# A change to a kernel

A Trainium2 kernel in raw Bass. Each change is traced through the code before it is run; then its result is given, and at the end why.

## The inputs

From the reference program:

~~~python
kernel_name = 'mk_flamingo_gated_d2_seqx_r4_2b5f93'
~~~

The reference program's inputs, by name, type and shape:

~~~text
x: float32 [4, 512, 512]
fside_BxS2xS2_0: float32 [4, 512, 512]
ctx_1024: float32 [4, 512, 256]
g_xattn: float32 [2]
g_ffn: float32 [2]
L0_ffn_w_up: float32 [1024, 512]
L0_ffn_w_down: float32 [512, 1024]
L1_xattn_Wq: float32 [128, 256]
L1_xattn_bq: float32 [128]
L1_xattn_Wk: float32 [128, 256]
L1_xattn_bk: float32 [128]
L1_ffn_w_norm: float32 [512]
L1_ffn_w_router: float32 [512, 32]
L1_ffn_w_gate: float32 [32, 512, 352]
L1_ffn_w_up: float32 [32, 512, 352]
L1_ffn_w_down: float32 [32, 352, 512]
L1_ffn_sw_gate: float32 [512, 1408]
L1_ffn_sw_up: float32 [512, 1408]
L1_ffn_sw_down: float32 [1408, 512]
L1_ffn_w_shared_gate: float32 [512, 1]
~~~

## The kernel

This version passes the check below. Parts that the changes do not touch are left out, as marked.

~~~python
from contextlib import ExitStack
import concourse.bass as bass
from concourse import mybir
F32 = mybir.dt.float32
BF16 = mybir.dt.bfloat16
F16 = mybir.dt.float16
U32 = mybir.dt.uint32
ALU = mybir.AluOpType
ACT = mybir.ActivationFunctionType
AX = mybir.AxisListType
P = 128
BATCH, SEQ, D = 4, 512, 512
TPB = SEQ // P
NT = BATCH * TPB
DC = D // P
IA = 256
IB = 1024
IBC = IB // P
HC = IBC // 2
CTX = 256
CC = CTX // P
E, TOPK, F, CAP = 32, 4, 352, 256
FS = 1408
FSC = FS // P
SHARED_PIECES = ([(1, j, j + 1, FS) for j in range(DC)] + [(2, 0, 3, D), (2, 3, 6, D), (2, 6, 9, D), (2, 9, 11, D)]
                 + [(0, 0, 2, FS), (0, 2, 4, FS)])
LATE = 8
PIECES_OF = [range(0, 3), range(3, 5), range(5, 7), range(7, LATE)]
FCH = [(0, 128), (128, 128), (256, 96)]
SLOTS = E * CAP
MAGIC = 12582912.0
TAB = 3 * P + E + 1 + NT * TOPK + 1
TINY = 1e-6
WS = 64.0
RS = 2.0 ** -9
TERMS = [(0, 0), (1, 0), (0, 1)]
def flamingo_block(nc, x, fside, ctx, g_xattn, g_ffn, wupT, wdownT, WqT, bq, WkT, bk, w_norm, w_router,
                   w_gate, w_up, w_down, sw_gate, sw_up, sw_down, w_sgate, ctxT, const_tab, const_had, out):
    dispatched = nc.dram_tensor("dispatched_rows", [SLOTS + NT * P * TOPK, 2 * D], F16, kind="Internal").ap()
    shared_pairs = [nc.dram_tensor(f"shared_pairs{w}", [P, 2 * DC * FS], F16, kind="Internal").ap() for w in range(3)]
    expert_out = nc.dram_tensor("expert_rows", [SLOTS, D], F32, kind="Internal").ap()
    with ExitStack() as stack:
        def sb(name, shape, dt):
            return stack.enter_context(nc.sbuf_tensor(name, shape, dt))
        def sem(name):
            return stack.enter_context(nc.semaphore(name))
        X = sb("X", [P, NT * D], F32)
# ... lines 48 to 54 left out
        arena = sb("arena", [P, 27072], F32)
        small = sb("small", [P, 640], F32)
        small_u = sb("small_u", [P, 2 * NT * TOPK], U32)
        def part(at, n):
            return arena[:, at:at + n]
# ... lines 60 to 66 left out
        XR = rows_mem[:, :].bitcast(F16).rearrange("p (t c) -> p t c", t=NT)
        XRT = rowsT_mem[:, :].bitcast(F16).rearrange("p (a j t) -> p a j t", a=2, j=DC)
        had = rowsT_mem[:, 0:IBC * IB // 2].bitcast(F16)
        cursor = [0]
        def scal(n):
            cursor[0] += n
            assert cursor[0] <= 640
            return small[:, cursor[0] - n:cursor[0]]
        banks = stack.enter_context(nc.psum_tensor("banks", [P, 8 * 512], F32))
# ... lines 76 to 81 left out
        ident_ready = sem("ident_ready")
        passed = {n: sem("passed_" + n) for n in ("pe", "act", "dve", "pool", "sp")}
        tanh_ready = sem("tanh_ready")
        var_ready = sem("var_ready")
# ... lines 86 to 111 left out
        b_lo = sem("b_lo")
        b_sqhi = sem("b_sqhi")
        b_sqlo = sem("b_sqlo")
        wb_tot = sem("wb_tot")
        b_xn = sem("b_xn")
# ... lines 117 to 124 left out
        b_up = sem("b_up")
        b_relu = sem("b_relu")
        b_squared = sem("b_squared")
        b_sq = sem("b_sq")
        b_down = sem("b_down")
        b_done = sem("b_done")
        wc_in = sem("wc_in")
        ctxT_in = sem("ctxT_in")
# ... lines 133 to 196 left out
        def wait(eng, who, signal, value):
            eng.wait_ge(signal, value)
            eng.sem_inc(passed[who], 1)
        def xtile(T):
            return X[:, bass.ds(T * D, D)] if not isinstance(T, int) else X[:, T * D:(T + 1) * D]
        ROT = [2, 3, 6, 7]
        gates = scal(4)
# ... lines 204 to 228 left out
        bias_qk = scal(2)
        sgate = scal(NT)
        sg_e = scal(NT)
        choice_w = scal(NT * TOPK)
        rmax = scal(NT)
        rsum = scal(NT)
        phalf = scal(4)
        mhalf4 = scal(4)
        scatter_at = small_u[:, 0:NT * TOPK]
        gather_at = small_u[:, NT * TOPK:2 * NT * TOPK]
        fs_buf = [part(2048 * s, 2048).rearrange("p (t c) -> p t c", t=TPB) for s in range(2)]
        cx_buf = [part(4096 + 1024 * s, 1024).rearrange("p (t c) -> p t c", t=TPB) for s in range(2)]
        xnA = part(6144, 2048).rearrange("p (t c) -> p t c", t=TPB)
        scaled = part(8192, 4096).rearrange("p (t c) -> p t c", t=8)
        intsT = part(14336, 2048).bitcast(BF16).rearrange("p (j t) -> p j t", j=DC)
        hA = part(16384, 2048).rearrange("p (t c) -> p t c", t=TPB)
        actA = part(18432, 1024).rearrange("p (t c) -> p t c", t=TPB)
        fold = part(19456, 1024).rearrange("p (w k c) -> p w k c", w=2, k=1)
        wupR = rows_mem[:, 0:DC * IB]
        wdownR = rows_mem[:, DC * IB:DC * IB + IBC * D]
        wupQ = part(22464, 2048).bitcast(BF16).rearrange("p (j o) -> p j o", j=DC)
        wdownQ = part(24512, 2048).bitcast(BF16).rearrange("p (j o) -> p j o", j=IBC)
        zero = part(26560, 512)
        xnB = part(0, 2048).rearrange("p (t c) -> p t c", t=TPB)
        xn16 = part(2048, 2048).bitcast(F16).rearrange("p (t c) -> p t c", t=TPB)
        xnT16 = part(4096, 1024).bitcast(F16).rearrange("p (s c) -> p s c", s=2)
        magB = part(5120, 2048).rearrange("p (s c) -> p s c", s=2)
        qBT = part(8192, 1024).bitcast(BF16).rearrange("p (j t) -> p j t", j=DC)
        sq16 = part(9216, 4096).bitcast(F16).rearrange("p (a h k t) -> p a h k t", a=2, h=2, k=HC)
        reluB = part(13312, 1024).rearrange("p (s c) -> p s c", s=2)
        sqB = part(16384, 512)
        keepB = part(18432, 2048).rearrange("p (k c) -> p k c", k=HC)
        sumdiff = [part(at, 1024).rearrange("p (h c) -> p h c", h=2) for at in (14336, 20480)]
        q2T = part(15360, 1024).bitcast(BF16).rearrange("p (s k t) -> p s k t", s=2, k=IBC)
        scrB = rowsT_mem[:, IBC * IB // 2:]
        ctT = part(16896, 1024).rearrange("p (k n) -> p k n", k=CC)
        wqk = part(17920, 512).rearrange("p (w k d) -> p w k d", w=2, k=CC)
        qk = part(4096, 1024).rearrange("p (w n) -> p w n", w=2)
        prob = part(18432, 2048).rearrange("p (t n) -> p t n", t=TPB)
        probT = part(20480, 2048).rearrange("p (j n) -> p j n", j=TPB)
        xnC = part(0, 2048).rearrange("p (t c) -> p t c", t=TPB)
        xnCT = part(2048, 2048).rearrange("p (j n) -> p j n", j=DC)
        SWN = DC * FS
        sw16 = [part(SWN * w, SWN).bitcast(F16).rearrange("p (a n) -> p a n", a=2) for w in range(3)]
        swg = sw16[0].rearrange("p a (j f) -> p a j f", j=DC)
        swu = sw16[1].rearrange("p a (j f) -> p a j f", j=DC)
        swd = sw16[2].rearrange("p a (j h) -> p a j h", j=FSC)
        stage = [rows_mem[:, 5120 + 1536 * (n % 2):6656 + 1536 * (n % 2)] if n < LATE else
                 part(16896 + SWN // 2 * (n % 2), SWN // 2) for n in range(len(SHARED_PIECES))]
        hS = part(16896, FSC * SEQ).bitcast(F16).rearrange("p (a j t) -> p a j t", a=2, j=FSC)
        siluS = part(22528, 1024).rearrange("p (s c) -> p s c", s=2)
        normw = part(22528, 512)
        wrt = part(23040, DC * (E + 1)).rearrange("p (j e) -> p j e", j=DC)
        wrt16 = part(23172, DC * (E + 1)).bitcast(F16).rearrange("p (a j e) -> p a j e", a=2, j=DC)
        xnD = part(23320, 2048).rearrange("p (t c) -> p t c", t=TPB)
        xrD = part(25400, 1024).rearrange("p (s c) -> p s c", s=2)
        rt32 = part(23552, 512).rearrange("p (t e) -> p t e", e=E)
        rt16 = [part(24064 + 256 * i, 256).bitcast(F16).rearrange("p (t e) -> p t e", e=E) for i in range(8)]
        top_v = part(26112, NT * 8).rearrange("p (t k) -> p t k", k=8)
        top_i = part(26240, NT * 8).bitcast(U32).rearrange("p (t k) -> p t k", k=8)
        top_f = part(26368, NT * 8).rearrange("p (t k) -> p t k", k=8)
        rcol = [part(26496 + NT * TOPK * i, NT * TOPK).rearrange("p (t k) -> p t k", k=TOPK) for i in range(7)]
        EG, ED = DC * F, 3 * D
# ... lines 292 to 297 left out
        GU_PIECES = [(0, EG, P), (EG, EG, P)]
        DN_PIECES = [(2 * EG, 2 * D, P), (2 * EG + 2 * D, D, F - 2 * P)]
# ... lines 300 to 314 left out
        EARLY = BATCH - 1
        block = stack.enter_context(nc.Block())
        @block.sync
        def _(sp):
# ... lines 319 to 331 left out
            sp.dma_start(wupR.rearrange("p (j o) -> p j o", j=DC),
                         wupT.rearrange("(j p) o -> p j o", p=P)).then_inc(wb_in, 16)
            sp.dma_start(wdownR.rearrange("p (j o) -> p j o", j=IBC),
                         wdownT.rearrange("(j p) o -> p j o", p=P)).then_inc(wb_in, 16)
            sp.dma_start(had, const_had).then_inc(had_in, 16)
# ... lines 337 to 347 left out
            def load_piece(n):
                src, j0, j1, w0 = SHARED_PIECES[n]
                if n >= 2:
                    sp.wait_ge(sw_lo, n - 1)
                sp.dma_start(stage[n][:, 0:(j1 - j0) * w0].rearrange("p (j f) -> p j f", f=w0),
                             (sw_gate, sw_up, sw_down)[src][j0 * P:j1 * P, :].rearrange("(j p) f -> p j f", p=P)
                             ).then_inc(shared_in[n % 2], 16)
# ... lines 355 to 371 left out
            def load_gate_up(e, s):
                for n, w in enumerate((w_gate, w_up)):
                    sp.dma_start(eraw[s][:, EG * n:EG * (n + 1)].rearrange("p (j f) -> p j f", j=DC),
                                 w[bass.ds(e, 1), :, :].rearrange("a (j p) f -> p (a j) f", p=P)).then_inc(gu_in[s], 16)
            def load_down(e, s):
                sp.dma_start(eraw[s][:, 2 * EG:2 * EG + 2 * D].rearrange("p (j h) -> p j h", j=2),
                             w_down[bass.ds(e, 1), 0:2 * P, :].rearrange("a (j p) h -> p (a j) h", p=P)).then_inc(dn_in[s], 16)
                sp.dma_start(eraw[s][0:F - 2 * P, 2 * EG + 2 * D:],
                             w_down[bass.ds(e, 1), 2 * P:F, :].rearrange("a p h -> p (a h)")).then_inc(dn_in[s], 16)
            def load_rows(e, s):
                sp.dma_start(erow[s], dispatched[bass.ds(e * CAP, CAP), :].rearrange("(c p) h -> p c h", p=P)).then_inc(er_in[s], 16)
            def store_expert(e, s):
                wait(sp, "sp", e_y, 2 * e + 4)
                sp.dma_start(expert_out[bass.ds(e * CAP, CAP), :].rearrange("(c p) h -> p c h", p=P), ey[s]).then_inc(y_out[s], 16)
# ... lines 386 to 399 left out
            def expert_dma(e, s, last):
                wait(sp, "sp", e_rowsT, 2 * e + 2)
                load_rows(e + 2, s)
                if not last:
                    wait(sp, "sp", gu_lo, 2 * e + 4)
                    load_gate_up(e + 3, 1 - s)
                wait(sp, "sp", dn_lo, 2 * e + 2)
                load_down(e + 2, s)
            expert_dma(0, 0, False)
            def two_experts(i):
                expert_dma(2 * i + 1, 1, False)
                store_expert(2 * i, 0)
                expert_dma(2 * i + 2, 0, False)
                store_expert(2 * i + 1, 1)
            with sp.Fori(0, 2 * DC) as i:
                two_experts(i)
                for w, back in enumerate((gate_back, up_back)):
                    sp.dma_start(back[:, bass.ds(i, 1), :], shared_pairs[w].rearrange("p (n f) -> p n f", f=FS)[:, bass.ds(i, 1), :]
                                 ).then_inc(pairs_back[0], 16)
            with sp.Fori(2 * DC, (E - 4) // 2) as i:
                two_experts(i)
            expert_dma(E - 3, 1, True)
            for e in range(E - 4, E):
                store_expert(e, e % 2)
            sp.wait_ge(y_out[0], 16 * (E // 2) + 16)
            sp.wait_ge(y_out[1], 16 * (E // 2) + 16)
            sp.dma_start(swd2, shared_pairs[2].rearrange("p (a j h) -> p a j h", a=2, j=FSC)).then_inc(pairs_back[1], 16)
            for T in range(NT):
                sp.wait_ge(combined, TOPK * (T + 1))
                if T >= TPB * EARLY:
                    sp.wait_ge(s_added, T + TPB + 1)
                sp.dma_start(out[T // TPB, (T % TPB) * P:(T % TPB + 1) * P, :], xtile(T)).then_inc(final_out, 16)
            sp.wait_ge(final_out, 16 * NT)
        @block.gpsimd
        def _(pool):
            pool.memset(zero, 0.0).then_inc(zeroed, 1)
            pool.memset(phalf, 0.5).then_inc(zeroed, 1)
            pool.memset(mhalf4, -0.5).then_inc(zeroed, 1)
            pool.wait_ge(zeroed, 3)
            def invroot(seq):
                wait(pool, "pool", var_ready, seq + 1)
                pool.tensor_tensor(rstd, veps, mhalf4, ALU.pow).then_inc(root_ready, 1)
            def root_of_ratio(q, n):
                wait(pool, "pool", q_ratio, q + 1)
                pool.tensor_tensor(root[:, 0:n], ratio[:, 0:n], phalf[:, 0:n], ALU.pow).then_inc(q_root, 1)
            invroot(0)
            with pool.Fori(0, BATCH - 1) as b:
                root_of_ratio(2 * b, DC)
                invroot(b + 1)
                root_of_ratio(2 * b + 1, CC)
            root_of_ratio(2 * BATCH - 2, DC)
            root_of_ratio(2 * BATCH - 1, CC)
            with pool.Fori(BATCH, 2 * BATCH + 2) as seq:
                invroot(seq)
            def row_roots(b, seq):
                invroot(seq)
                wait(pool, "pool", ms_ready, b + 1)
                pool.tensor_tensor(rms, ms, mhalf4, ALU.pow).then_inc(rms_ready, 1)
            with pool.Fori(0, BATCH - 2) as b:
                row_roots(b, 2 * BATCH + 2 * b + 2)
                invroot(2 * BATCH + 2 * b + 3)
            for b in (BATCH - 2, BATCH - 1):
                row_roots(b, 3 * BATCH + b)
            pool.wait_ge(r_index, 1)
            pool.wait_ge(rows_cleared, 16)
            for T in range(NT):
                for k in range(TOPK):
                    c = T * TOPK + k
                    pool.indirect_dma_start(
                        out=dispatched, out_offset=bass.IndirectOffsetOnAxis(ap=scatter_at[:, c:c + 1], axis=0),
                        in_=XR[:, T, :], in_offset=None).then_inc(scattered, 16)
            pool.wait_ge(y_out[0], 16 * (E // 2) + 16)
            pool.wait_ge(y_out[1], 16 * (E // 2) + 16)
            for T in range(NT):
                for k in range(TOPK):
                    c = T * TOPK + k
                    if c >= 4:
                        pool.wait_ge(combined, c - 3)
                    pool.indirect_dma_start(
                        out=grow[c % 4], out_offset=None, in_=expert_out,
                        in_offset=bass.IndirectOffsetOnAxis(ap=gather_at[:, c:c + 1], axis=0)).then_inc(gathered[c % 4], 16)
        @block.scalar
        def _(act):
# ... lines 483 to 487 left out
            def scale_rows(q, C, t):
                wait(act, "act", q_inv, 2 * q + t // 4 + 1)
                act.activation(scaled[:, t, 0:C], scaled[:, t, 0:C], ACT.Identity, bias=magic,
                               scale=rowinv[:, t:t + 1]).then_inc(q_magic, 1)
            def copy_ints(q, C, nk, t):
                wait(act, "act", q_intT, 8 * q + t + 1)
                act.activation(intsT[:, 0:nk, t * P:(t + 1) * P],
                               bank[4 + t % 2][:, 0:C].rearrange("p (j t) -> p j t", j=nk),
                               ACT.Identity, bias=unmagic, scale=1.0).then_inc(q_lhs, 1)
            def stage_a_act(b):
                for r in range(2):
                    C = D if r == 0 else CTX
# ... lines 500 to 518 left out
            for w, raw in enumerate((wupR, wdownR)):
                act.activation(scrB, raw, ACT.Abs, accum_out=wsum[:, w:w + 1]).then_inc(wb_sum, 1)
                act.drain()
            with act.Fori(1, BATCH - 1) as b:
                stage_a_act(b)
            act.wait_ge(wb_scale, 1)
# ... lines 525 to 527 left out
            def high_parts(b):
                for t in range(TPB):
                    wait(act, "act", b_xn, TPB * b + t + 1)
                    act.activation(xn16[:, t, 0:D], xnB[:, t, :], ACT.Copy).then_inc(b_hi, 1)
            def copy_rows(b, t):
                wait(act, "act", b_xnT, TPB * b + t + 1)
                act.activation(xnT16[:, t % 2, :], bankh[t % 2], ACT.Copy).then_inc(b_xnTs, 1)
            def magic_1(b, t):
                wait(act, "act", b_inv, 2 * TPB * b + t + 1)
                act.activation(magB[:, t % 2, 0:D], bank[ROT[t]][:, :], ACT.Identity, bias=magic,
                               scale=bs[:, 8 * t + 1:8 * t + 2]).then_inc(b_magic, 1)
            def copy_ints_1(b, t):
                wait(act, "act", b_intT, 2 * TPB * b + t + 1)
                act.activation(qBT[:, :, t * P:(t + 1) * P],
                               bank[4 + t % 2][:, :].rearrange("p (j t) -> p j t", j=DC), ACT.Identity, bias=unmagic,
                               scale=1.0).then_inc(b_q, 1)
            def magic_2(b, t):
                wait(act, "act", b_inv, 2 * TPB * b + TPB + t + 1)
                act.activation(magB[:, t % 2, :], banks[:, 1024 * (t % 2):1024 * (t % 2 + 1)],
                               ACT.Identity, bias=magic, scale=bs[:, 8 * t + 4:8 * t + 5]).then_inc(b_magic, 1)
            def copy_ints_2(b, t):
                wait(act, "act", b_intT, 2 * TPB * b + TPB + t + 1)
                act.activation(q2T[:, t % 2, :, :], banks[:, 2048:3072].rearrange("p (k t) -> p k t", k=IBC),
                               ACT.Identity, bias=unmagic, scale=1.0).then_inc(b_q, 1)
            def square_high(b, p):
                wait(act, "act", b_sq, HC * b + p + 1)
                act.activation(sq16[:, 0, :, p, :], sumdiff[p % 2], ACT.Copy).then_inc(b_sqhi, 1)
            def stage_b_act(b, more):
                copy_rows(b, 2)
# ... lines 557 to 564 left out
                copy_ints_1(b, 3)
                for c in range(IBC):
                    wait(act, "act", b_up, IBC * b + c + 1)
                    if c >= 2:
                        wait(act, "act", b_squared, IBC * b + c - 1)
                    act.activation(reluB[:, c % 2, :], bank[6 + c % 2][:, :], ACT.Relu, scale=RS).then_inc(b_relu, 1)
                    if c > HC:
                        square_high(b, c - HC - 1)
                square_high(b, HC - 1)
                magic_2(b, 0)
                if more:
# ... lines 576 to 586 left out
            copy_rows(0, 1)
            with act.Fori(0, BATCH - 1) as b:
                stage_b_act(b, True)
            stage_b_act(BATCH - 1, False)
            def rows_high(T):
                act.wait_ge(d_xr, T + 1)
                act.activation(XR[:, T, 0:D], xrD[:, T % 2, :], ACT.Copy).then_inc(d_hi, 1)
            def rows_T(T):
                act.wait_ge(d_xrT, T + 1)
                act.activation(XRT[:, :, :, T * P:(T + 1) * P].rearrange("p a j t -> p (a j) t"),
                               bankh[6 + T % 2].rearrange("p (j t) -> p j t", t=P), ACT.Copy).then_inc(d_xT, 1)
            def shared_high(n):
                src, j0, j1, w0 = SHARED_PIECES[n]
                act.wait_ge(shared_in[n % 2], 16 * (n // 2 + 1))
                act.activation(sw16[src][:, 0, j0 * w0:j1 * w0], stage[n][:, 0:(j1 - j0) * w0], ACT.Copy,
                               scale=WS).then_inc(sw_hi, 1)
# ... lines 603 to 644 left out
            def shared_act(b, first, silu=siluS, h=hS):
                for c in range(FSC):
                    wait(act, "act", s_gu, FSC * b + c + 1)
                    wait(act, "act", s_h, FSC * b + c + 1)
                    act.activation(silu[:, c % 2, :], bank[4 + 2 * (c % 2)][:, :], ACT.Silu,
                                   scale=1.0 / WS).then_inc(s_silu, 1)
                    wait(act, "act", s_mul, FSC * b + c + 3)
                    act.activation(h[:, 0, c, :], silu[:, c % 2, :], ACT.Copy).then_inc(s_hi, 1)
                    if first and c == 0:
                        act.wait_ge(r_shift, 1)
                        act.activation(rt32, rt32, ACT.Exp, scale=1.0 / WS).then_inc(r_exp, 1)
# ... lines 656 to 658 left out
            def split_high(s, piece, signal):
                c0, cn, pn = piece
                act.activation(ew16[s][0:pn, 0, c0:c0 + cn], eraw[s][0:pn, c0:c0 + cn], ACT.Copy, scale=WS).then_inc(signal, 1)
            def copy_rowsT(e, s):
                for a in range(2):
                    wait(act, "act", e_rowsT, 2 * e + a + 1)
                    act.activation(erT[s][:, a, :, :], bankh[a].rearrange("p (j t) -> p j t", j=DC),
                                   ACT.Copy).then_inc(e_xT, 1)
# ... lines 667 to 696 left out
        def _(pe):
            pe.wait_ge(const_in, 80)
            pe.wait_ge(ident_ready, 1)
            def spread(dst, col, n):
                for j in range(n):
                    last = pe.matmul(dst[:, j * P:(j + 1) * P], col[:, j:j + 1].to_broadcast([P, P]), ident,
                                     start=True, stop=True)
                return last
            def stage_a_pe(b):
                for r in range(2):
                    C = D if r == 0 else CTX
# ... lines 708 to 727 left out
                    for t in range(TPB):
                        if t >= 2:
                            wait(pe, "pe", a_h if r == 0 else a_out, TPB * b + t - 1)
                        for j in range(nk):
                            last = pe.matmul(bank[6 + t % 2][:, :], intsT[:, j, t * P:(t + 1) * P],
# ... lines 733 to 740 left out
            def rows_in(b, t):
                wait(pe, "pe", b_lo, TPB * b + t + 1)
                for j in range(2 * DC):
                    last = pe.transpose(bankh[t % 2][:, j * P:(j + 1) * P], xn16[:, t, j * P:(j + 1) * P], identh[:, :])
                last.then_inc(b_xnT, 1)
            def rotate_1(b, t):
                wait(pe, "pe", b_xnTs, TPB * b + t + 1)
                for j in range(2 * DC):
                    last = pe.matmul(bank[ROT[t]][:, :], xnT16[:, t % 2, j * P:(j + 1) * P],
                                     had[:, (j % DC) * IB:(j % DC) * IB + D], start=(j == 0), stop=(j == 2 * DC - 1))
                last.then_inc(b_rot, 1)
            def ints_1(b, t):
                wait(pe, "pe", b_magic, 2 * TPB * b + t + 1)
                for j in range(DC):
                    last = pe.transpose(bank[4 + t % 2][:, j * P:(j + 1) * P], magB[:, t % 2, j * P:(j + 1) * P], ident)
                last.then_inc(b_intT, 1)
            def rotate_2_part(t, h, a, k):
                return pe.matmul(bank[2 * (t % 2) + h][:, :], sq16[:, a, h, k, t * P:(t + 1) * P],
                                 had[:, k * IB:k * IB + 512], start=(a == 0 and k == 0), stop=(a == 1 and k == HC - 1))
            def ints_2(b, t):
                wait(pe, "pe", b_magic, 2 * TPB * b + TPB + t + 1)
                for k in range(IBC):
                    last = pe.transpose(banks[:, 2048 + k * P:2048 + (k + 1) * P], magB[:, t % 2, k * P:(k + 1) * P], ident)
                last.then_inc(b_intT, 1)
            def rotate_2(b, t):
                for h in range(2):
                    for a in range(2):
                        if h == 1 and a == 1:
                            ints_2(b, t - 1)
                        for k in range(HC):
                            last = rotate_2_part(t, h, a, k)
                last.then_inc(b_rot, 1)
            def down_b(b, t):
                wait(pe, "pe", b_q, 2 * TPB * b + TPB + t + 1)
                if t >= 2:
                    wait(pe, "pe", b_done, TPB * b + t - 1)
                for k in range(IBC):
                    last = pe.matmul(bank[6 + t % 2][:, :], q2T[:, t % 2, k, :], wdownQ[:, k, :],
                                     start=(k == 0), stop=(k == IBC - 1))
                last.then_inc(b_down, 1)
            def stage_b_pe(b, more):
# ... lines 782 to 793 left out
                for c in range(IBC):
                    if c >= 2:
                        wait(pe, "pe", b_relu, IBC * b + c - 1)
                    for j in range(DC):
                        last = pe.matmul(bank[6 + c % 2][:, :], wupQ[:, j, c * P:(c + 1) * P], qBT[:, j, :],
                                         start=(j == 0), stop=(j == DC - 1))
                    last.then_inc(b_up, 1)
                for p in range(HC):
                    wait(pe, "pe", b_sqlo, HC * b + p + 1)
                    for h in range(2):
                        for a in range(2):
# ... lines 805 to 825 left out
            def rows_D(T):
                pe.wait_ge(d_lo, T + 1)
                if T >= 2:
                    pe.wait_ge(d_xT, T - 1)
                for j in range(2 * DC):
                    last = pe.transpose(bankh[6 + T % 2][:, j * P:(j + 1) * P], XR[:, T, j * P:(j + 1) * P], identh[:, :])
                last.then_inc(d_xrT, 1)
            def router(T):
                at = (T % 8) * (E + 1)
                for n, (xp, wp) in enumerate(TERMS):
                    for j in range(DC):
                        last = pe.matmul(bank[2 + T // 8][:, at:at + E + 1], XRT[:, xp, j, T * P:(T + 1) * P],
                                         wrt16[:, wp, j, :], start=(n == 0 and j == 0), stop=(n == 2 and j == DC - 1))
                if T == NT - 1:
                    last.then_inc(d_logit, 1)
# ... lines 841 to 923 left out
            def rows_transpose(s):
                for a in range(2):
                    for j in range(DC):
                        for c in range(2):
                            last = pe.transpose(bankh[a][:, j * CAP + c * P:j * CAP + (c + 1) * P],
                                                erow[s][:, c, a * D + j * P:a * D + (j + 1) * P], identh[:, :])
                    last.then_inc(e_rowsT, 1)
# ... lines 931 to 945 left out
            def down(e, s):
                wait(pe, "pe", e_h, 3 * e + 3)
                wait(pe, "pe", dn_lo, 2 * e + 2)
                for t in range(2):
                    wait(pe, "pe", e_y, 2 * e + t + 1)
                    for c, (f0, fn) in enumerate(FCH):
                        for n, (hp, wp) in enumerate(TERMS):
                            last = pe.matmul(bank[5 + t][:, :], eh[s][0:fn, hp, c, t * P:(t + 1) * P],
                                             ewd[s][0:fn, wp, c, :], start=(n == 0 and c == 0), stop=(n == 2 and c == 2))
                    last.then_inc(e_down, 1)
# ... lines 956 to 958 left out
            gate_up(0, 0, 16)
            with pe.Fori(0, E // 2 - 1) as i:
                gate_up(2 * i + 1, 1, 16 * i + 32)
                down(2 * i, 0)
# ... lines 963 to 972 left out
        def _(dve):
# ... lines 974 to 989 left out
            def statistics(b):
                for t in range(TPB):
                    dve.bn_stats(bn[:, 6 * t:6 * t + 6], xtile(TPB * b + t))
                dve.drain()
                for t in range(TPB):
                    dve.bn_aggr(mv[:, 2 * t:2 * t + 2], bn[:, 6 * t:6 * t + 6])
                dve.drain()
                dve.tensor_scalar(veps, mv.rearrange("p (t k) -> p t k", k=2)[:, :, 1], 1e-5, None,
                                  ALU.add).then_inc(var_ready, 1)
            def centre(seq, b, dst, signal):
                wait(dve, "dve", root_ready, seq + 1)
                for t in range(TPB):
                    last = dve.tensor_scalar(dst[:, t, :], xtile(TPB * b + t), mv[:, 2 * t:2 * t + 1],
                                             rstd[:, t:t + 1], ALU.subtract, ALU.mult)
                    if signal is not None:
                        last.then_inc(signal, 1)
                dve.drain()
            def layernorm(seq, b, dst, signal):
                statistics(b)
                centre(seq, b, dst, signal)
            def column_maxima(src, w, C):
                dve.tensor_reduce(fold[:, w, 0, 0:C], src.rearrange("p t c -> p c t"), AX.X, ALU.max,
                                  apply_absolute_value=True).then_inc(q_fold, 1)
# ... lines 1013 to 1045 left out
            def weight_scales():
                dve.wait_ge(wb_tot, 1)
                dve.tensor_scalar(wscale, bank[4][:, 0:2], 1.0 / (IB * D), 1e-5, ALU.mult, ALU.max)
                dve.drain()
                dve.tensor_tensor(outscale, wscale[:, 1:2], tg[:, 1:2], ALU.mult)
                dve.reciprocal(winv, wscale).then_inc(wb_scale, 1)
            def ternary(w, raw, dst):
                dve.wait_ge(wb_magic, w + 1)
                dve.tensor_scalar(raw, raw, MAGIC + 1.0, MAGIC - 1.0, ALU.min, ALU.max)
                dve.drain()
                dve.tensor_scalar(dst.rearrange("p j o -> p (j o)"), raw, MAGIC, None, ALU.subtract).then_inc(wb_ready, 1)
            def normalise(b):
                layernorm(BATCH + b, b, xnB, b_xn)
                low_parts(b)
            def low_parts(b):
                for t in range(TPB):
                    wait(dve, "dve", b_hi, TPB * b + t + 1)
                    dve.tensor_tensor(xn16[:, t, D:2 * D], xnB[:, t, :], xn16[:, t, 0:D], ALU.subtract).then_inc(b_lo, 1)
            def stage_a(b, half, landed, more):
                quantise(2 * b, D, xnA, fs_buf[half])
                wait(dve, "dve", ctx_in[half], landed)
                column_maxima(cx_buf[half], 1, CTX)
                if more:
                    statistics(b + 1)
                    centre(b + 1, b + 1, xnA, None)
                else:
                    ternary(0, wupR, wupQ)
                wait(dve, "dve", q_wbc, 2 * b + 1)
# ... lines 1074 to 1086 left out
                if more:
                    wait(dve, "dve", fside_in[1 - half], landed + 16 * half)
                    column_maxima(fs_buf[1 - half], 1, D)
                    column_maxima(xnA, 0, D)
                else:
                    ternary(1, wdownR, wdownQ)
                wait(dve, "dve", q_wbc, 2 * b + 2)
                for t in range(TPB):
# ... lines 1095 to 1099 left out
                                             scaled[:, 7, :], ALU.mult, ALU.mult).then_inc(a_out, 1)
                    if t % 2:
                        dve.drain()
                        for u in (t - 1, t):
                            last = dve.tensor_tensor(xtile(TPB * b + u), xtile(TPB * b + u), hA[:, u, :], ALU.add)
                last.then_inc(a_used, 1)
                dve.drain()
            layernorm(0, 0, xnA, None)
            dve.wait_ge(fside_in[0], 16)
            column_maxima(fs_buf[0], 1, D)
            column_maxima(xnA, 0, D)
            dve.wait_ge(x_in, 16)
            with dve.Fori(0, BATCH // 2 - 1) as pair:
                for half in range(2):
                    stage_a(2 * pair + half, half, 16 * pair + 16, True)
            stage_a(BATCH - 2, 0, 16 * (BATCH // 2), True)
            weight_scales()
            stage_a(BATCH - 1, 1, 16 * (BATCH // 2), False)
            normalise(0)
            def scale_1(b, t):
                v = bs[:, 8 * t:8 * t + 8]
                wait(dve, "dve", b_rot, 2 * TPB * b + t + 1)
                dve.tensor_reduce(v[:, 5:6], bank[ROT[t]][:, :], AX.X, ALU.max, apply_absolute_value=True)
                dve.drain()
                dve.tensor_scalar(v[:, 0:1], v[:, 5:6], c1, 1e-5, ALU.mult, ALU.max)
                dve.drain()
                dve.reciprocal(v[:, 2:3], v[:, 0:1])
                dve.tensor_scalar(v[:, 3:4], v[:, 0:1], 1.0 / 127.0, wscale[:, 0:1], ALU.mult, ALU.mult)
                dve.drain()
                dve.tensor_scalar(v[:, 1:2], v[:, 2:3], 127.0 * c1, None, ALU.mult).then_inc(b_inv, 1)
            def square(b, c):
                wait(dve, "dve", b_relu, IBC * b + c + 1)
                dve.drain()
                dve.tensor_tensor(keepB[:, c, :] if c < HC else sqB, reluB[:, c % 2, :], reluB[:, c % 2, :],
                                  ALU.mult).then_inc(b_squared, 1)
            def pair(b, p):
                dve.drain()
                dve.tensor_tensor(sumdiff[p % 2][:, 0, :], keepB[:, p, :], sqB, ALU.add)
                dve.tensor_tensor(sumdiff[p % 2][:, 1, :], keepB[:, p, :], sqB, ALU.subtract).then_inc(b_sq, 1)
            def square_low(b, p):
                wait(dve, "dve", b_sqhi, HC * b + p + 1)
                dve.tensor_tensor(sq16[:, 1, :, p, :], sumdiff[p % 2], sq16[:, 0, :, p, :], ALU.subtract).then_inc(b_sqlo, 1)
            def scale_2(b, t):
                v = bs[:, 8 * t:8 * t + 8]
                wait(dve, "dve", b_rot, 2 * TPB * b + TPB + t + 1)
                dve.tensor_reduce(v[:, 6:8], banks[:, 1024 * (t % 2):1024 * (t % 2 + 1)].rearrange("p (h c) -> p h c", h=2),
                                  AX.X, ALU.max, apply_absolute_value=True)
                dve.tensor_scalar(v[:, 5:6], v[:, 3:4], v[:, 3:4], c2, ALU.mult, ALU.mult)
                dve.drain()
                dve.tensor_scalar(v[:, 0:1], v[:, 6:7], v[:, 7:8], v[:, 5:6], ALU.max, ALU.mult)
                dve.drain()
                dve.tensor_scalar(v[:, 6:7], v[:, 0:1], 1e-5, None, ALU.max)
                dve.drain()
                dve.reciprocal(v[:, 7:8], v[:, 6:7])
                dve.drain()
                dve.tensor_scalar(v[:, 4:5], v[:, 7:8], v[:, 5:6], 127.0, ALU.mult, ALU.mult).then_inc(b_inv, 1)
                dve.tensor_scalar(v[:, 0:1], v[:, 6:7], 1.0 / 127.0, outscale, ALU.mult, ALU.mult)
                dve.drain()
            def add_b(b, t):
                T = TPB * b + t
                wait(dve, "dve", b_down, T + 1)
                dve.scalar_tensor_tensor(xtile(T), bank[6 + t % 2][:, :], bs[:, 8 * t:8 * t + 1], xtile(T),
                                         ALU.mult, ALU.add).then_inc(b_done, 1)
            def stage_b(b, more):
                for t in range(TPB):
                    scale_1(b, t)
                for c in range(IBC):
                    square(b, c)
                    if c >= HC:
                        pair(b, c - HC)
                    if c > HC:
                        square_low(b, c - HC - 1)
                square_low(b, HC - 1)
                if more:
                    statistics(b + 1)
                scale_2(b, 0)
                if more:
                    centre(BATCH + b + 1, b + 1, xnB, b_xn)
                if more:
                    low_parts(b + 1)
                scale_2(b, 1)
                add_b(b, 0)
                scale_2(b, 2)
                add_b(b, 1)
                scale_2(b, 3)
                add_b(b, 2)
                add_b(b, 3)
            with dve.Fori(0, BATCH - 1) as b:
                stage_b(b, True)
            stage_b(BATCH - 1, False)
            def shared_low(n):
                src, j0, j1, w0 = SHARED_PIECES[n]
                dve.wait_ge(sw_hi, n + 1)
                dve.scalar_tensor_tensor(sw16[src][:, 1, j0 * w0:j1 * w0], stage[n][:, 0:(j1 - j0) * w0], WS,
                                         sw16[src][:, 0, j0 * w0:j1 * w0], ALU.mult, ALU.subtract).then_inc(sw_lo, 1)
            def low_rows(T):
                dve.wait_ge(d_hi, T + 1)
                dve.tensor_tensor(XR[:, T, D:2 * D], xrD[:, T % 2, :], XR[:, T, 0:D], ALU.subtract).then_inc(d_lo, 1)
            def rows_centre(b):
                layernorm(min(2 * BATCH + 2 * b + 2, 4 * BATCH - 1), b, xnD, None)
                dve.tensor_tensor(ms, rstd, rstd, ALU.mult)
                dve.drain()
                dve.tensor_tensor(ms, ms, mv.rearrange("p (t k) -> p t k", k=2)[:, :, 1], ALU.mult)
                dve.drain()
                dve.tensor_scalar(ms, ms, 1e-6, None, ALU.add).then_inc(ms_ready, 1)
            def rows_scale(b):
                if b == 0:
                    dve.wait_ge(router_in, 48)
                dve.wait_ge(rms_ready, b + 1)
                for t in range(TPB):
                    T = TPB * b + t
# ... lines 1211 to 1213 left out
                    dve.scalar_tensor_tensor(xrD[:, t % 2, :], xnD[:, t, :], rms[:, t:t + 1], normw,
                                             ALU.mult, ALU.mult).then_inc(d_xr, 1)
                    dve.scalar_tensor_tensor(xtile(T), xnD[:, t, :], tg[:, 3:4], xtile(T), ALU.mult, ALU.add)
                low_rows(TPB * b + 2)
                low_rows(TPB * b + 3)
                dve.drain()
            layernorm(2 * BATCH, 0, xnC, c_xn)
            for b in range(BATCH):
# ... lines 1222 to 1235 left out
                for t in range(TPB):
                    dve.wait_ge(c_mix, TPB * b + t + 1)
                    dve.scalar_tensor_tensor(xtile(TPB * b + t), bank[2 + t][:, :], tg[:, 2:3], xtile(TPB * b + t),
                                             ALU.mult, ALU.add).then_inc(c_done, 1)
                dve.drain()
                for n in PIECES_OF[b]:
                    shared_low(n)
                if b == 1:
                    dve.wait_ge(rw_hi, 1)
                    dve.scalar_tensor_tensor(wrt16[:, 1, :, :], wrt, WS, wrt16[:, 0, :, :],
                                             ALU.mult, ALU.subtract).then_inc(rw_lo, 1)
            rows_centre(BATCH - 1)
            rows_scale(BATCH - 1)
            shared_low(LATE)
            shared_low(LATE + 1)
            def per_tile(v, n=NT):
                return v.unsqueeze(2).to_broadcast([P, n, E])
# ... lines 1253 to 1255 left out
            def route_shift():
                dve.wait_ge(r_exp, 2)
                logits = [bank[2 + h][:, 0:8 * (E + 1)].rearrange("p (t e) -> p t e", e=E + 1)[:, :, 0:E] for h in range(2)]
                for h in range(2):
                    dve.tensor_reduce(rmax[:, 8 * h:8 * h + 8], logits[h], AX.X, ALU.max)
                dve.drain()
                for h in range(2):
                    last = dve.tensor_tensor(rt32[:, 8 * h:8 * h + 8, :], logits[h], per_tile(rmax[:, 8 * h:8 * h + 8], 8),
                                             ALU.subtract)
                last.then_inc(r_shift, 1)
            def route_probs():
                dve.wait_ge(r_exp, 3)
                dve.tensor_reduce(rsum, rt32, AX.X, ALU.add)
                dve.tensor_scalar(sg_e, sg_e, 1.0, None, ALU.add)
                dve.drain()
                dve.reciprocal(rmax, rsum)
                dve.reciprocal(sgate, sg_e)
                dve.drain()
                dve.tensor_tensor(rt32, rt32, per_tile(rmax), ALU.mult)
                dve.tensor_scalar(sgate, sgate, tg[:, 3:4], 1.0 / WS, ALU.mult, ALU.mult)
                dve.drain()
            def route_top():
                for T in range(NT):
                    dve.max(top_v[:, T, :], rt32[:, T, :])
                dve.drain()
                for T in range(NT):
                    dve.max_index(top_i[:, T, :], top_v[:, T, :], rt32[:, T, :])
                dve.drain()
                dve.tensor_copy(top_f, top_i)
                dve.drain()
            def route_mask():
                iota_all = iota.unsqueeze(1).to_broadcast([P, NT, E])
                for k in range(TOPK):
                    dve.tensor_tensor(picked[k], iota_all, per_tile(top_f[:, :, k]), ALU.is_equal)
                dve.drain()
                dve.tensor_tensor(scan[0], picked[0], picked[1], ALU.add)
                dve.tensor_tensor(scan[1], picked[2], picked[3], ALU.add)
                dve.drain()
                dve.tensor_tensor(mask, scan[0], scan[1], ALU.add).then_inc(r_mask, 1)
            def route_scan():
                dve.wait_ge(r_rank, 1)
# ... lines 1297 to 1301 left out
                while step < NT:
                    dve.tensor_copy(scan[1 - a][:, 0:step, :], scan[a][:, 0:step, :])
                    dve.tensor_tensor(scan[1 - a][:, step:NT, :], scan[a][:, step:NT, :], scan[a][:, 0:NT - step, :], ALU.add)
                    dve.drain()
                    a, step = 1 - a, 2 * step
                dve.tensor_tensor(scan[a], scan[a], bank[0][:, :].rearrange("p (t e) -> p t e", e=E), ALU.add)
                dve.drain()
                for k in range(TOPK):
                    dve.tensor_tensor(picked[k], picked[k], scan[a], ALU.mult)
                dve.drain()
            def route_index():
                for k in range(TOPK):
                    dve.tensor_reduce(pos[:, :, k], picked[k], AX.X, ALU.add)
                dve.drain()
                dve.tensor_scalar(ok, pos, float(CAP), None, ALU.is_lt)
                dve.tensor_scalar(low, pos, float(CAP - 1), None, ALU.min)
                dve.tensor_scalar(t0, top_f[:, :, 0:TOPK], float(CAP), None, ALU.mult)
                dve.drain()
                dve.tensor_tensor(dest, t0, pos, ALU.add)
                dve.tensor_tensor(low, t0, low, ALU.add)
                dve.tensor_tensor(kept_w, top_v[:, :, 0:TOPK], ok, ALU.mult)
                dve.drain()
                dve.tensor_scalar(choice_w.rearrange("p (t k) -> p t k", k=TOPK), kept_w, tg[:, 3:4], 1.0 / WS,
                                  ALU.mult, ALU.mult)
                dve.tensor_tensor(dest, dest, spare, ALU.subtract)
                dve.tensor_copy(gather_at.rearrange("p (t k) -> p t k", k=TOPK), low)
                dve.drain()
                dve.tensor_tensor(dest, dest, ok, ALU.mult)
                dve.drain()
                dve.tensor_tensor(dest, dest, spare, ALU.add)
                dve.drain()
                dve.tensor_copy(scatter_at.rearrange("p (t k) -> p t k", k=TOPK), dest).then_inc(r_index, 1)
            def shared_inner(b, c, silu=siluS, h=hS):
                wait(dve, "dve", s_silu, FSC * b + c + 1)
                dve.scalar_tensor_tensor(silu[:, c % 2, :], bank[5 + 2 * (c % 2)][:, :], 1.0 / WS, silu[:, c % 2, :],
                                         ALU.mult, ALU.mult).then_inc(s_mul, 1)
                wait(dve, "dve", s_hi, FSC * b + c + 1)
                dve.tensor_tensor(h[:, 1, c, :], silu[:, c % 2, :], h[:, 0, c, :], ALU.subtract).then_inc(s_h, 1)
            def shared_add(b, t):
                T = TPB * b + t
                wait(dve, "dve", s_out, T + 1)
                dve.scalar_tensor_tensor(xtile(T), bank[t][:, :], sgate[:, T:T + 1] if isinstance(T, int) else
                                         sgate[:, bass.ds(T, 1)], xtile(T), ALU.mult, ALU.add).then_inc(s_added, 1)
            dve.wait_ge(rows_cleared, 16)
            route_shift()
# ... lines 1347 to 1358 left out
            def split_low(s, piece, done, value, signal):
                c0, cn, pn = piece
                wait(dve, "dve", done, value)
                dve.scalar_tensor_tensor(ew16[s][0:pn, 1, c0:c0 + cn], eraw[s][0:pn, c0:c0 + cn], WS,
                                         ew16[s][0:pn, 0, c0:c0 + cn], ALU.mult, ALU.subtract).then_inc(signal, 1)
            def inner(e, s, more):
                for c, (f0, fn) in enumerate(FCH):
                    wait(dve, "dve", e_silu, 3 * e + c + 1)
                    dve.scalar_tensor_tensor(esilu[0:fn, c, :], bank[2 + c][0:fn, CAP:2 * CAP], 1.0 / WS,
                                             esilu[0:fn, c, :], ALU.mult, ALU.mult).then_inc(e_mul, 1)
                    wait(dve, "dve", e_hi, 3 * e + c + 1)
                    dve.tensor_tensor(eh[s][0:fn, 1, c, :], esilu[0:fn, c, :], eh[s][0:fn, 0, c, :],
                                      ALU.subtract).then_inc(e_h, 1)
                    if more and c < 2:
                        split_low(1 - s, GU_PIECES[c], gu_hi, 2 * e + c + 3, gu_lo)
                split_low(s, DN_PIECES[0], dn_hi, 2 * e + 1, dn_lo)
                split_low(s, DN_PIECES[1], dn_hi, 2 * e + 2, dn_lo)
            def output(e, s, i):
                wait(dve, "dve", y_out[s], 16 * i + 16)
                for t in range(2):
                    wait(dve, "dve", e_down, 2 * e + t + 3)
                    dve.tensor_copy(ey[s][:, t, :], bank[5 + t][:, :]).then_inc(e_y, 1)
# ... lines 1381 to 1391 left out
            def combine(c):
                T = c // TOPK
                dve.wait_ge(gathered[c % 4], 16 * (c // 4 + 1))
                dve.scalar_tensor_tensor(xtile(T), grow[c % 4], choice_w[:, c:c + 1], xtile(T),
                                         ALU.mult, ALU.add).then_inc(combined, 1)
                dve.drain()
            for c in range(FSC):
# ... lines 1399 to 1407 left out
_INS = ["x", "fside_BxS2xS2_0", "ctx_1024", "g_xattn", "g_ffn", "w_up_T", "w_down_T", "Wq_T", "L1_xattn_bq", "Wk_T",
        "L1_xattn_bk", "L1_ffn_w_norm", "L1_ffn_w_router", "L1_ffn_w_gate", "L1_ffn_w_up", "L1_ffn_w_down",
        "L1_ffn_sw_gate", "L1_ffn_sw_up", "L1_ffn_sw_down", "L1_ffn_w_shared_gate", "ctx_T", "const_tab", "const_had"]
def kernel(**inputs):
# ... lines 1412 to 1437 left out
    for name in _INS:
        a = _np.ascontiguousarray(given[name])
        arrays[f"in_{name}_dram"] = a
        args.append(nc.dram_tensor(f"in_{name}_dram", a.shape, _mybir.dt.from_np(a.dtype), kind="ExternalInput").ap())
    out = nc.dram_tensor("out_0_dram", (BATCH, SEQ, D), _mybir.dt.float32, kind="ExternalOutput").ap()
# ... lines 1443 to 1446 left out
~~~

## The check

Each version is built for the chip and then run in the instruction-level simulator with its race detector on. The run must end, and the outputs must be finite and agree with the reference within bounds. A version can fail by a data race, a semaphore race, a deadlock, NaN or inf, wrong values, a read of memory that it has not written, or a refusal by the build. The simulator fills memory that was never written with NaN and refuses most reads of bytes that still belong to an earlier tile.

## Change 1, to the kernel above

~~~diff
--- before.py
+++ after.py
@@ -256,7 +256,7 @@
         qBT = part(8192, 1024).bitcast(BF16).rearrange("p (j t) -> p j t", j=DC)
         sq16 = part(9216, 4096).bitcast(F16).rearrange("p (a h k t) -> p a h k t", a=2, h=2, k=HC)
         reluB = part(13312, 1024).rearrange("p (s c) -> p s c", s=2)
-        sqB = part(16384, 512)
+        sqB = part(7168, 1024).rearrange("p (s c) -> p s c", s=2)
         keepB = part(18432, 2048).rearrange("p (k c) -> p k c", k=HC)
         sumdiff = [part(at, 1024).rearrange("p (h c) -> p h c", h=2) for at in (14336, 20480)]
         q2T = part(15360, 1024).bitcast(BF16).rearrange("p (s k t) -> p s k t", s=2, k=IBC)
@@ -449,7 +449,21 @@
                 root_of_ratio(2 * b + 1, CC)
             root_of_ratio(2 * BATCH - 2, DC)
             root_of_ratio(2 * BATCH - 1, CC)
-            with pool.Fori(BATCH, 2 * BATCH + 2) as seq:
+            def squares(b):
+                for c in range(IBC):
+                    wait(pool, "pool", b_relu, IBC * b + c + 1)
+                    if c >= HC + 2:
+                        wait(pool, "pool", b_sq, HC * b + c - HC - 1)
+                    elif c >= HC:
+                        wait(pool, "pool", b_sqlo, HC * b)
+                    pool.tensor_tensor(keepB[:, c, :] if c < HC else sqB[:, c % 2, :], reluB[:, c % 2, :],
+                                       reluB[:, c % 2, :], ALU.mult).then_inc(b_squared, 1)
+            invroot(BATCH)
+            squares(0)
+            with pool.Fori(0, BATCH - 1) as b:
+                invroot(BATCH + 1 + b)
+                squares(b + 1)
+            for seq in range(2 * BATCH, 2 * BATCH + 2):
                 invroot(seq)
             def row_roots(b, seq):
                 invroot(seq)
@@ -1127,15 +1141,13 @@
                 dve.tensor_scalar(v[:, 3:4], v[:, 0:1], 1.0 / 127.0, wscale[:, 0:1], ALU.mult, ALU.mult)
                 dve.drain()
                 dve.tensor_scalar(v[:, 1:2], v[:, 2:3], 127.0 * c1, None, ALU.mult).then_inc(b_inv, 1)
-            def square(b, c):
-                wait(dve, "dve", b_relu, IBC * b + c + 1)
-                dve.drain()
-                dve.tensor_tensor(keepB[:, c, :] if c < HC else sqB, reluB[:, c % 2, :], reluB[:, c % 2, :],
-                                  ALU.mult).then_inc(b_squared, 1)
             def pair(b, p):
-                dve.drain()
-                dve.tensor_tensor(sumdiff[p % 2][:, 0, :], keepB[:, p, :], sqB, ALU.add)
-                dve.tensor_tensor(sumdiff[p % 2][:, 1, :], keepB[:, p, :], sqB, ALU.subtract).then_inc(b_sq, 1)
+                wait(dve, "dve", b_squared, IBC * b + HC + p + 1)
+                if p >= 2:
+                    wait(dve, "dve", b_sqhi, HC * b + p - 1)
+                    dve.drain()
+                dve.tensor_tensor(sumdiff[p % 2][:, 0, :], keepB[:, p, :], sqB[:, p % 2, :], ALU.add)
+                dve.tensor_tensor(sumdiff[p % 2][:, 1, :], keepB[:, p, :], sqB[:, p % 2, :], ALU.subtract).then_inc(b_sq, 1)
             def square_low(b, p):
                 wait(dve, "dve", b_sqhi, HC * b + p + 1)
                 dve.tensor_tensor(sq16[:, 1, :, p, :], sumdiff[p % 2], sq16[:, 0, :, p, :], ALU.subtract).then_inc(b_sqlo, 1)
@@ -1163,12 +1175,10 @@
             def stage_b(b, more):
                 for t in range(TPB):
                     scale_1(b, t)
-                for c in range(IBC):
-                    square(b, c)
-                    if c >= HC:
-                        pair(b, c - HC)
-                    if c > HC:
-                        square_low(b, c - HC - 1)
+                for p in range(HC):
+                    pair(b, p)
+                    if p:
+                        square_low(b, p - 1)
                 square_low(b, HC - 1)
                 if more:
                     statistics(b + 1)
~~~

### Trace

1. The diff, hunk by hunk.
 - `sqB` moves from arena columns 16384–16895 (one slot) to 7168–8191 (two slots of 512).
 - Pool: the loop `Fori(BATCH, 2 * BATCH + 2)` over `invroot` is split, and `squares(b)` goes between its trips. It touches `b_relu`, `b_sq`, `b_sqlo`, `b_squared`, `reluB`, `keepB`, `sqB`.
 - DVE: `square` is removed with its `b_relu` wait and drain. `pair` now waits on `b_squared`, and for p >= 2 on `b_sqhi` with a drain.
 - `stage_b`: the loop over eight `c` becomes a loop over four `p`.

2. New place of `sqB`. Stage B neighbours: `magB = part(5120, 2048)` ends at 7167, `qBT = part(8192, 1024)` starts at 8192, `xnT16` ends at 5119, and `sq16` starts at 9216. No stage B buffer in the printed list overlaps 7168–8191. The stage A owner is `xnA`, 6144–8191. Can Pool overwrite `xnA` too early? The first write is c=4 of b=0, after `b_relu` 5. ACT gives that only after `b_up`, which needs `qBT`. That comes from `copy_ints_1`, after `ints_1` waited for `b_magic`, after `magic_1` waited for `b_inv` from `scale_1`. DVE issues `scale_1(0, t)` after `normalise(0)`, hence after all of stage A on its queue. PE's wait for `b_q` before the up matmuls is in left-out lines, untouched by the diff. The DVE readers of `xnA` are behind this chain.

3. Next owner of 7168–8191: `sw16[1] = part(5632, 5632)`, whose high half is 5632–8447. ACT writes it in `shared_high`, reached after `stage_b_act(BATCH - 1, False)`. There `square_high(b, HC - 1)` waited for `b_sq` 16, which the last `pair` gives after reading `sqB`. Pool's last write precedes it through `b_squared` 32. The low half at 8448 and above lies outside. The region is handed over in order.

4. Pool to DVE data. `pair(b,p)` waits `b_squared >= 8b + 4 + p + 1`. For b=0: p=0 waits 5, so squares c=0..4 are complete, covering `keepB[0]` and `sqB[0]` (c=4, slot 4 % 2 = 0). p=1 waits 6: `keepB[1]`, `sqB[1]`. p=3 waits 8: `keepB[3]`, and c=7 in slot 1. For b=3, p=0 waits 29, which is 24 + 5. Pool alone increments `b_squared`, once per `tensor_tensor`; the Trainium skill (GPSIMD Engine Reference) says completion is reached when all eight cores have finished and writes have landed. Each core keeps to its own 16 partitions and works in order, so the count cannot name a later square with an earlier one missing. Slots and counts match.

5. Reuse of `sqB` by Pool. c=6 waits `b_sq >= 4b + 1`: `pair(b,0)` has read slot 0. c=7 waits `4b + 2`: `pair(b,1)` has read slot 1. c=4 and c=5 take the `elif`, `b_sqlo >= 4b`. For b=1 that is 4, so `square_low(0,3)` is complete; it had waited `b_sqhi` 4, hence `b_sq` 4, hence every pair of b=0. For b=0 the value is 0, met at once, and no earlier pair exists. The increment sits on the subtract, while the add also reads the slot. Is the add covered? The Trainium skill (PSUM page) calls the VectorE queue strict FIFO, and its DVE page holds the next op until the pipe empties; the add's output `sumdiff[:, 0]` is also what ACT reads after the same `b_sq`. Covered.

6. Reuse of `keepB`. Pool writes `keepB[c]` of b+1 for c=0..3 with only the `b_relu` wait. Could `pair(b,3)` still be reading? ACT issues relu c=0 of b+1 after `square_high(b, 3)`, which waited `b_sq >= 4b + 4`. So `b_relu >= 8(b+1) + 1` implies all four pairs finished. Ordered through ACT.

7. Reuse of `reluB`. Relu c >= 2 waits `b_squared >= 8b + c - 1`, so square c-2 is complete: relu 2 waits 1, relu 7 waits 6. Relu 0 and 1 of b+1 have no such wait, and their slots were last read by squares 6 and 7. `pair(b,3)` needs `b_squared` 8b+8, and ACT needed its `b_sq`, so both squares are complete. Holds with Pool as reader.

8. `sumdiff` and the removed drains. `pair(b,2)` rewrites slot 0, read by ACT `square_high(b,0)` and DVE `square_low(b,0)`. The new wait is `b_sqhi >= 4b + 1`, and the drain follows `square_low(b,0)`, already issued at p=1. p=3: `b_sqhi >= 4b + 2`, `square_low(b,1)` issued at p=2. p=0 and p=1 have no drain; the previous readers are `square_low(b-1,2)` and `(b-1,3)`, followed by the drains of `scale_2` and `scale_1`. `square_low` reads what `pair` wrote on the same engine; the path `b_sq` → ACT → `b_sqhi` is a semaphore between them. The removed drains also separated `scale_1` from `scale_2`; two drains remain at p=2 and p=3, and `v[:, 3:4]` already has a drain after it in `scale_1`.

9. Deadlock, b=0. Pool runs `invroot(4)` (var_ready 5, from `normalise(0)`), then squares 0..3 as relus arrive. ACT relu 4 needs `b_squared` 3; relu 5 needs 4. Then `square_high(0)` needs `b_sq` 1: `pair(0)` needs `b_squared` 5, and square 4 needs `b_relu` 5, already given. `pair(1)` needs 6, and square 5 needs `b_relu` 6, given before `square_high(0)`. Relu 6 needs `b_squared` 5. Square 6 needs `b_relu` 7 and `b_sq` 1. `pair(2)` needs `b_squared` 7 and `b_sqhi` 1. `square_high(1)` needs `b_sq` 2; relu 7 needs `b_squared` 6. Square 7 needs `b_relu` 8 and `b_sq` 2; `pair(3)` needs 8 and `b_sqhi` 2. No cycle.

10. Placement of `invroot`. After `squares(0)` Pool waits var_ready 6; DVE gives it in `statistics(1)`, after `square_low(0,3)`, needing nothing further from Pool. `centre(BATCH + 1, ...)` waits `root_ready` 6, given by `invroot(5)`. Middle trip b=1: `invroot(6)`, then `squares(2)`. Last trip b=2: `invroot(7)`, then `squares(3)`. `stage_b(3, False)` calls no statistics. Then seq 8 and 9, as the old loop's last two trips. Total 4..9, same counts.

11. Semaphores and legality. `b_squared` changes its sole incrementer from DVE to Pool; `b_sq`, `b_sqlo` stay with DVE and `b_sqhi` with ACT. All are monotonic, with no clear printed. The new Pool operands are fp32 SBUF tiles of shape [128, 512], no PSUM. `wait_ge` with 0 is trivially met. Expressions such as `HC * (b + 1) + c - 5` are of the kind ACT uses already. fp32 multiply gives the same values. `stage_b_act` and `stage_b_pe` are partly left out, so other waits there are not judged; all counts they could use are unchanged.

12. Weighing. No fault was found. The riskiest new access is Pool's write of `sqB` in slots 0 and 1 for c=4, 5 of the next batch, closed by `wait(pool, "pool", b_sqlo, HC * b)`. The other is `pair` rewriting `sumdiff`, closed by `wait(dve, "dve", b_sqhi, HC * b + p - 1)` and its drain. Small doubt remains over the left-out lines and the zero-valued wait. The forecast is a pass.

Verdict before the run: it passes the check (chance of passing: 90 in 100).

### Result

The version passed the check. It also gave the right result on a Trainium2 chip.

## Why change 1 passed

A near version failed with a data race:

~~~text
RaceCondition: Single-core race (core 0)
WRITE(arena) without proper synchronization with prior op WRITE(arena) that updates ctxT_in to 16, but this WRITE only waited on ctxT_in >= 0. The prior op is SDMA packets on HWDGE queue of SP (qSPDynamicHW) engines 0,1,2,3,4,5,6,7,8,9,10,11,12,13,14,15 (#21 on engine 0).
Prior Instruction I-77 :  SP DMACopy out=[dt.float32@arena_set+16896:[[27072, 128], [512, 2], [1, 512]]] in=[dt.float32@in_ctx_T_dram_set:[[512, 128], [65536, 2], [1, 512]]] queue=qSPDynamicHW mode=Copy oob_is_err=True cce_op=AluOpType.bypass single_packet=False ant_dge_precooked=True  update:S[ctxT_in]+=16
[cut]
~~~

From that version to this one:

~~~diff
--- before.py
+++ after.py
@@ -257,5 +257,5 @@
         sq16 = part(9216, 4096).bitcast(F16).rearrange("p (a h k t) -> p a h k t", a=2, h=2, k=HC)
         reluB = part(13312, 1024).rearrange("p (s c) -> p s c", s=2)
-        sqB = part(16384, 1024).rearrange("p (s c) -> p s c", s=2)
+        sqB = part(7168, 1024).rearrange("p (s c) -> p s c", s=2)
         keepB = part(18432, 2048).rearrange("p (k c) -> p k c", k=HC)
         sumdiff = [part(at, 1024).rearrange("p (h c) -> p h c", h=2) for at in (14336, 20480)]
~~~

The easiest place to break was the second slot of `sqB`. The old buffer, `part(16384, 512)`, ended at column 16895, one short of `ctT = part(16896, 1024)`. Doubling it in place, as the near version did with `part(16384, 1024)`, puts slot 1 on columns 16896–17407. The message names the SP DMA into `arena_set+16896`, two runs of 512, that is 16896–17919, and a WRITE that waited only on `ctxT_in >= 0`. That write is likely the square into slot 1, first at c=5; the message is cut before naming it.

The line that keeps this version right is `sqB = part(7168, 1024)`. It fills exactly the gap between `magB` (5120–7167) and `qBT` (from 8192). `ctT` is not in it. The gap's stage A owner, `xnA` (6144–8191), is finished before `b_relu` can rise, because `magic_1` needs `b_inv`, which DVE gives only after stage A. The next owner, the high half of `sw16[1]` (5632–8447), is written by ACT after `square_high` has waited for the last `b_sq`.

The deciding rule comes from the code and the message: each arena column needs an enforced order between successive owners, such as a semaphore wait or, within one engine, an explicit drain, DMA writes included. The slots themselves are ordered by `b_sq` and `b_sqlo` for Pool and by `b_squared` for DVE.

The trace in hindsight. The forecast was right. Steps 2 and 3 decided it, clearing columns 7168–8191 against earlier, current and later owners; steps 4 to 10 recount correctly.

Step 5 quotes only half of the DVE page. The page does say that the next op waits until the pipe empties, but it also calls this a start-to-start gap, not a visibility fence, and says a next op that is not held starts earlier. The page therefore does not support step 5's "Covered" as a general rule. The passing runs match the add being finished but prove no such rule.

The trace omits that Pool's `keepB` (18432–20479) also lies on `actA` and `fold`; the chain of step 2 orders DVE's accesses there. Step 12 gives two waits more credit than they earn. The `b_relu` wait at c=4 and c=5 already implies that every pair of the previous batch is done, by the chain of step 6, and `square_low(b, p - 2)` has already waited for the same `b_sqhi` value before `pair(b, p)`. Steps 2 and 11 lean on left-out PE and ACT lines. The result settles the doubt about the zero-valued `b_sqlo` wait.

To carry over. When a buffer in a hand-laid arena is doubled or moved, add up its new column range and check it against every other `part(...)` range, including buffers of a later stage that a DMA fills early, and name the wait that orders each overlap.
